# A change to a kernel

A Trainium2 kernel in raw Bass. Each change is traced through the code before it is run; then its result is given, and at the end why.

## The inputs

The reference program's inputs, by name, type and shape:

~~~text
L0_attn_x: float32 [8, 512, 128]
L0_attn_wq: float32 [128, 128]
L0_attn_bq: float32 [128]
L0_attn_wk: float32 [128, 128]
L0_attn_bk: float32 [128]
L0_attn_wv: float32 [128, 128]
L0_attn_bv: float32 [128]
L0_attn_wp: float32 [128, 128]
L0_attn_bp: float32 [128]
L0_ffn_weight: float32 [128, 128]
L0_ffn_bias: float32 [128]
~~~

## The kernel

This version passes the check below. Parts that the changes do not touch are left out, as marked.

~~~python
from contextlib import ExitStack
import numpy as np
import concourse.bass as bass
from concourse import mybir
F32 = mybir.dt.float32
F32R = mybir.dt.float32r
BF16 = mybir.dt.bfloat16
U32 = mybir.dt.uint32
ALU = mybir.AluOpType
ACT = mybir.ActivationFunctionType
X = mybir.AxisListType.X
P = 128
# ... lines 13 to 16 left out
N_HEAD = 16
# ... lines 18 to 21 left out
def build_layer(nc, x, proj_wT, ffn_w, bias_cols, bias_rows, tables, out):
    B, T, C = x.shape
    H, D = N_HEAD, C // N_HEAD
    NT = T // P
    NP = H // 2
    NG = H // 4
    SLOTS = 10
    NB = C // BLOCK
    VW = 32
    assert C == P and D == 8 and NT == 4 and NG == 4 and B % 2 == 0
    q_dram = nc.dram_tensor("q_parts", (2, P, T), F32).ap()
    k_dram = nc.dram_tensor("k_parts", (2, P, T), F32).ap()
    with ExitStack() as ctx:
# ... lines 35 to 38 left out
        def sem(name):
            return ctx.enter_context(nc.semaphore(name))
# ... lines 41 to 47 left out
        WQ, WQS, WK, WKS, WV, WO = range(6)
# ... lines 49 to 56 left out
        xT = sb("xT", [P, T])
        rot_a = sb("rot_a", [P, 2, T])
        rot_b = sb("rot_b", [P, 2, T])
        part_hi = sb("part_hi", [P, 2, T], F32R)
        qs = [sb(f"qs{i}", [P, NP, T], F32R) for i in range(2)]
        ks = [sb(f"ks{i}", [P, NP, 2, T], F32R) for i in range(2)]
        val = [sb(f"val{i}", [P, NT, H, VW]) for i in range(2)]
        negmax = sb("negmax", [P, 2, 2, 2, NT])
        maxrow = sb("maxrow", [16, 2, P], F32R)
        prob = [sb(f"prob{i}", [P, SLOTS, T]) for i in range(2)]
        y_raw = sb("y_raw", [P, 2, T])
        rden = sb("rden", [P, NT, 4])
        y_tok = sb("y_tok", [P, NT, H, D])
# ... lines 70 to 86 left out
        max_ps = [ps(f"max_ps{i}", [P, 2, T]) for i in range(2)]
        exp_ps = [ps(f"exp_ps{i}", [P, T]) for i in range(2)]
        val_ps = ps("val_ps", [P, T])
        misc = ps("misc", [P, T])
        const_in = sem("const_in")
# ... lines 92 to 98 stand in the diff
        stored = sem("stored")
        cleared_k = sem("cleared_k")
        cleared = sem("cleared")
        ones_set = sem("ones_set")
        masks_cast = sem("masks_cast")
        fw_step = sem("fw_step")
        misc_full = sem("misc_full")
        misc_free = sem("misc_free")
        rotated = sem("rotated")
        hi_done = sem("hi_done")
        lo_done = sem("lo_done")
        max_full = sem("max_full")
        max_done = sem("max_done")
        exp_full = sem("exp_full")
# ... lines 113 to 139 left out
        rstd2_done = sem("rstd2_done")
        nmr2_done = sem("nmr2_done")
        x2_done = sem("x2_done")
        block = ctx.enter_context(nc.Block())
        x_tiles = x.rearrange("b (i p) c -> b p i c", p=P)
# ... lines 145 to 176 stand in the diff
        def load_x(sp, f, use=None):
            if use is not None:
# ... lines 179 to 200 stand in the diff
                    part = r // 2 if which == 0 else r % 2
                    src = dram[part, 64 * s:64 * s + 64, :].rearrange("(p d) t -> d p t", d=D)
                    if which == 0:
                        sp.dma_start(qs[par][rows, :, :].bitcast(F32), src).then_inc(q_stacked, 16)
                    else:
                        sp.dma_start(ks[par][rows, :, s, :].bitcast(F32), src).then_inc(k_stacked, 16)
                if which == 0:
                    m = 64 * s + 32
                    sp.dma_start(qs[par][m:m + 1, :, :].bitcast(F32),
                                 ks[par][m + 8:m + 9, :, s, :].bitcast(F32)).then_inc(q_stacked, 16)
        def store(sp, b):
            sp.wait_ge(x2_done, b + 1)
            sp.dma_start(out_tiles[b], x2[:, :, :]).then_inc(stored, 16)
        @block.sync
        def _(sp):
            load_x(sp, 0)
            sp.dma_start(tab[:, :], tables).then_inc(const_in, 16)
            sp.dma_start(wT[:, :, :], proj_wT).then_inc(const_in, 16)
            sp.dma_start(bcol[:, :], bias_cols).then_inc(const_in, 16)
# ... lines 220 to 244 stand in the diff
        @block.tensor
        def _(pe):
            def transposes(use, src, width=P):
                pe.wait_ge(misc_free, use)
                for i in range(NT):
# ... lines 250 to 252 left out
            def turn_x(f, use):
                pe.wait_ge(x_loaded, 16 * (f + 1))
                pe.wait_ge(misc_free, use) if not (isinstance(use, int) and use == 0) else None
                for i in range(NT):
                    last = nc.tensor.transpose(misc[:, i * P:(i + 1) * P], x_in[:, i, :], ident)
                    if i == NT - 2:
                        pass
                last.then_inc(misc_full, 1)
            def project_front(use, w):
                pe.wait_ge(misc_free, use)
                nc.tensor.matmul(misc[:, :], wT[:, w, :], xT[:, :], start=True, stop=True).then_inc(misc_full, 1)
            def project_values(f, use):
                pe.wait_ge(misc_free, use)
                for i in range(NT):
                    last = nc.tensor.matmul(misc[:, i * P:(i + 1) * P], xT[:, i * P:(i + 1) * P],
                                            wT[:, WV, :], start=True, stop=True)
                last.then_inc(misc_full, 1)
            def score_unit(b, g, u, par):
                n = 5 * NG * b + 5 * g + u
# ... lines 272 to 278 stand in the diff
                bank = max_ps[u % 2] if g % 2 == 0 else max_ps[1 - u % 2]
                for j in range(2):
                    if u < 2:
                        parts = [(2 * u + j, 3, 0)]
                    elif u < 4:
# ... lines 284 to 286 left out
                    for c, i, at in parts:
                        p, s = head(g, c)
                        width = (i + 1) * P
                        nc.tensor.matmul(bank[:, j, at:at + width], qs[par][:, p, i * P:width],
                                         ks[par][:, p, s, 0:width], start=True, stop=False,
                                         skip_group_check=True)
                        last = nc.tensor.matmul(bank[:, j, at + width - P:at + width], ident_bf[:, :],
                                                causal_bf[:, :], start=False, stop=True,
                                                skip_group_check=True)
                last.then_inc(max_full, 1)
            def softmax_bank(b, g, k, par):
# ... lines 298 to 304 stand in the diff
                elif k < 8:
                    parts = [(k - 4, 3, 0), (k - 4, 1, P)]
                else:
                    parts = [(2 * (k - 8), 2, 0), (2 * (k - 8) + 1, 2, 2 * P)]
                for c, j, at in parts:
                    p, s = head(g, c)
                    last = nc.tensor.matmul(exp_ps[k % 2][:, at:at + T - j * P],
                                            ks[par][:, p, s, j * P:(j + 1) * P],
                                            qs[par][:, p, j * P:T], start=True, stop=True)
# ... lines 314 to 320 stand in the diff
                    if j == 0:
                        pr = prob[g % 2][:, c, :]
                    elif j == 1:
                        pr = prob[g % 2][:, 4 + c, P:T]
                    elif j == 3:
# ... lines 326 to 328 left out
                    last = nc.tensor.matmul(val_ps[32 * c:32 * c + VW, j * P:T],
                                            val[par][:, j, 4 * g + c, :], pr, start=j == 0, stop=j == 2,
# ... lines 331 to 333 left out
            def turn_max(b, g, use):
                pe.wait_ge(max_done, 5 * (NG * b + g + 1))
# ... lines 336 to 338 left out
            def turn_y(b, g, use):
                pe.wait_ge(y_copied, NG * b + g + 1)
# ... lines 341 to 362 left out
                                    ident).then_inc(misc_full, 1)
            pe.wait_ge(const_in, 16 * N_CONST)
            turn_x(0, 0)
            project_front(1, WQ)
            project_front(2, WQS)
# ... lines 368 to 373 stand in the diff
                score_unit(0, 0, u, 0)
# ... lines 375 to 383 stand in the diff
                        if k % 2 == 0:
                            if g < 2:
                                score_unit(b, g + 2, k // 2, par)
                            elif not last:
                                score_unit(b + 1, g - 2, k // 2, 1 - par)
                        if k in (0, 2, 4, 6) and not (first and g == 0):
                            j = (0, 1, 3, 2)[k // 2]
                            if g == 0:
# ... lines 392 to 420 stand in the diff
                            if (g, k) == (1, 2):
                                project_out(misc_at(g, k))
                            if (g, k) == (3, 1):
                                turn_xd(b - 1, misc_at(g, k))
                            if (g, k) == (3, 4):
# ... lines 426 to 436 stand in the diff
            turn_y_back(B - 1, TAIL["y_back"])
            project_out(TAIL["project"])
            turn_xd(B - 1, TAIL["xd"])
            linear(B - 1, TAIL["linear"])
        @block.scalar
        def _(act):
            def copy_misc(use, dst, src=None):
                act.wait_ge(misc_full, use + 1)
                nc.scalar.activation(dst, misc[:, :] if src is None else src, ACT.Copy).then_inc(misc_free, 1)
            def copy_xT(f, use):
                act.wait_ge(misc_full, use + 1)
# ... lines 448 to 460 stand in the diff
                act.wait_ge(misc_free, use + 1)
                for s in range(2):
                    act.dma_start(qs_now[0][64 * s + 32:64 * s + 33, 2 * g:2 * g + 2, :].bitcast(F32),
                                  maxrow[8 * s:8 * s + 8, g % 2, :].bitcast(F32)).then_inc(maxrow_in, 16)
            qs_now = [None]
# ... lines 466 to 472 stand in the diff
            def copy_y(b, g):
                n = NG * b + g
                act.wait_ge(val_full, n + 1)
                nc.scalar.activation(y_raw[:, g % 2, :], val_ps[:, :], ACT.Copy).then_inc(y_copied, 1)
            def norm(b, which, dst, src, ready, done):
                act.wait_ge(ready, b + 1)
                for i in range(NT):
                    last = nc.scalar.activation(dst[:, i, :], src[:, i, :], ACT.Identity,
# ... lines 481 to 497 stand in the diff
                            else:
                                max_rows(b + 1, 0, misc_at(g, k))
                        if k == 7 and not (first and g == 0):
                            if g == 0:
# ... lines 502 to 514 stand in the diff
                            if (g, k) == (1, 7):
                                norm(b - 1, 0, x1, x1, nmr1_done, x1_done)
# ... lines 517 to 532 stand in the diff
            copy_misc(TAIL["xd"], backT[:, :])
            act.wait_ge(stored, 16 * (B - 1))
            norm(B - 1, 1, x2, x2, nmr2_done, x2_done)
        @block.vector
        def _(dve):
# ... lines 538 to 545 stand in the diff
                                       ALU.add, ALU.mult).then_inc(misc_free, 1)
# ... lines 547 to 553 stand in the diff
                V.tensor_tensor(val[par][:, :, :, 0:D],
                                misc[:, :].rearrange("p (i h d) -> p i h d", i=NT, d=D), bias,
                                ALU.add).then_inc(misc_free, 1)
            def row_maxima(b, g, u):
                n = 5 * NG * b + 5 * g + u
# ... lines 559 to 572 left out
            def norm_y(b, g, use):
                dve.wait_ge(misc_full, use + 1)
                src = misc[:, :].rearrange("p (i c w) -> p i c w", i=NT, w=VW)
                V.reciprocal(rden[:, :, :], src[:, :, :, D]).then_inc(rden_set, 1)
                dve.wait_ge(rden_set, NG * b + g + 1)
                r = rden[:, :, :].rearrange("p i (c a) -> p i c a", a=1).broadcast_to([P, NT, 4, D])
                V.tensor_tensor(y_tok[:, :, 4 * g:4 * g + 4, :], src[:, :, :, 0:D], r, ALU.mult)\
# ... lines 580 to 585 left out
            def moments(b, use, which, h, st_done, mv_done):
                dve.wait_ge(misc_free, use + 1)
                for i in range(NT):
                    last = V.bn_stats(stats[:, which, i, :], h[:, i, :])
                last.then_inc(st_done, 1)
                ready = b + 1 if isinstance(b, int) else dve.snap(b + 1)
                dve.wait_ge(ones_set, 1)
                dve.wait_ge(st_done, ready)
                for i in range(NT):
                    last = V.bn_aggr(mv[:, which, i, :], stats[:, which, i, :])
                last.then_inc(mv_done, 1)
            def shift(b, which, rstd_done, done):
                dve.wait_ge(rstd_done, b + 1)
                V.scalar_tensor_tensor(nmr[:, which, :], mv[:, which, :, 0], -1.0, rstd[:, which, :],
# ... lines 600 to 621 left out
            def quantize_weights():
                amx, scl, inv = fw_s[:, 0, :], fw_s[:, 1, :], fw_s[:, 2, :]
                a, m, r, o = (fw_t[:, i, :, :] for i in range(4))
                def spread(v):
                    return v.rearrange("p (n a) -> p n a", a=1).broadcast_to([P, NB, BLOCK])
                def step(n, ins):
                    ins.then_inc(fw_step, 1)
                    dve.wait_ge(fw_step, n)
                step(1, V.tensor_reduce(amx, fw[:, :, :], X, ALU.max, apply_absolute_value=True))
                step(2, V.tensor_scalar(scl, amx, 1.0 / FP6_MAX, SCALE_FLOOR, ALU.mult, ALU.max))
                step(3, V.reciprocal(inv, scl))
                step(4, V.tensor_tensor(a, fw[:, :, :], spread(inv), ALU.mult))
                step(5, V.tensor_scalar(m.bitcast(U32), a.bitcast(U32), EXPONENT_BITS, None, ALU.bitwise_and))
                step(6, V.tensor_scalar(m, m, 1.0, None, ALU.max))
                step(7, V.scalar_tensor_tensor(r, m, MAGIC, a, ALU.mult, ALU.add))
                step(8, V.scalar_tensor_tensor(r, m, -MAGIC, r, ALU.mult, ALU.add))
                step(9, V.scalar_tensor_tensor(o, m, MAGIC_ODD, a, ALU.mult, ALU.add))
                step(10, V.scalar_tensor_tensor(o, m, -MAGIC_ODD, o, ALU.mult, ALU.add))
                step(11, V.tensor_tensor(o, o, r, ALU.min))
                step(12, V.tensor_tensor(o, o, spread(scl), ALU.mult))
            V.memset(ks[0][:, :, :, :].bitcast(F32), 0.0).then_inc(cleared_k, 1)
            dve.wait_ge(const_in, 16 * N_CONST)
            rotate_part(0, 1, 0, 0)
            rotate_part(0, 2, 0, 1)
            rotate_part(0, 3, 1, 0)
            rotate_part(0, 4, 1, 1)
            dve.wait_ge(cleared_k, 1)
            for s in range(2):
# ... lines 650 to 663 stand in the diff
                            if g < 2:
# ... lines 665 to 686 stand in the diff
                            if (g, k) == (1, 3):
                                moments(b - 1, misc_at(1, 2), 0, x1, st1_done, mv1_done)
                            if (g, k) == (1, 6):
                                shift(b - 1, 0, rstd1_done, nmr1_done)
                            if (g, k) == (1, 9):
                                block_scales(b - 1)
                            if (g, k) == (2, 3):
                                magic(b - 1)
                            if (g, k) == (2, 9):
                                lower(b - 1)
                            if (g, k) == (3, 4):
                                add_residual(b - 1, misc_at(g, k), x2, x1_bias, x1b_done)
                            if (g, k) == (3, 5):
# ... lines 700 to 710 stand in the diff
            shift(B - 1, 0, rstd1_done, nmr1_done)
            block_scales(B - 1)
            magic(B - 1)
            lower(B - 1)
# ... lines 715 to 718 left out
        def _(gp):
            G = nc.gpsimd
            ready_reg = gp.alloc_register("mask_ready")
            def rotate_sum(f, which, use):
                gp.wait_ge(misc_free, use + 1)
                G.tensor_tensor(rot_a[:, which, :], rot_a[:, which, :], rot_b[:, which, :], ALU.add)\
                    .then_inc(rotated, 1)
            def split_lo(f, which):
                gp.wait_ge(hi_done, 2 * f + 1 + which)
                G.tensor_tensor(rot_b[:, which, :], rot_a[:, which, :], part_hi[:, which, :].bitcast(F32),
                                ALU.subtract).then_inc(lo_done, 1)
            def mask(b, g, m):
                n = NG * SLOTS * b + SLOTS * g
                ready = n + 2 * m + 2
                if not isinstance(n, int):
                    gp.reg_mov(ready_reg, ready)
                    ready = gp.snap(ready_reg)
                gp.wait_ge(masks_cast, 2)
                gp.wait_ge(exp_done, ready)
                pr = prob[g % 2]
                if m < 2:
                    at, pattern = pr[:, 2 * m:2 * m + 2, 0:P], [[0, 2], [1, P]]
                elif m < 4:
                    at, pattern = pr[:, 2 * m:2 * m + 2, 0:2 * P], [[0, 2], [0, 2], [1, P]]
                else:
                    at = pr[:, 8:10, :].rearrange("p j (w c) -> p (j w) c", c=2 * P)[:, :, 0:P]
                    pattern = [[0, 4], [1, P]]
                G.affine_select(out=at, in_=at, compare_op=ALU.is_ge, fill=0.0, base=0, pattern=pattern,
# ... lines 747 to 753 stand in the diff
            def deviation(b, which, ready, mid, done):
                gp.wait_ge(ready, b + 1)
                G.tensor_tensor(vpe[:, which, :], mv[:, which, :, 1], eps4[:, :], ALU.add).then_inc(mid, 1)
                gp.wait_ge(mid, b + 1)
                G.tensor_tensor(rstd[:, which, :], vpe[:, which, :], half4[:, :], ALU.pow).then_inc(done, 1)
            def over_scales(b):
                gp.wait_ge(mxi_done, b + 1)
                inv = mxi[:, :].rearrange("p (n a) -> p n a", a=1).broadcast_to([P, NT * NB, BLOCK])
                G.tensor_tensor(xq[:, :, :], x1[:, :, :].rearrange("p i (n c) -> p (i n) c", c=BLOCK), inv,
# ... lines 763 to 769 stand in the diff
            def round_add(b, odd):
                gp.wait_ge(mag_done, b + 1)
                G.tensor_tensor(rnd[:, odd, :, :], xq[:, :, :], mag[:, odd, :, :], ALU.add).then_inc(add_done, 1)
            def round_sub(b, odd):
                gp.wait_ge(add_done, 2 * b + 1 + odd)
                G.tensor_tensor(rnd[:, odd, :, :], rnd[:, odd, :, :], mag[:, odd, :, :], ALU.subtract)\
                    .then_inc(rnd_done if odd else even_done, 1)
            def dequantize(b):
                gp.wait_ge(min_done, b + 1)
                s = mxs[:, :].rearrange("p (n a) -> p n a", a=1).broadcast_to([P, NT * NB, BLOCK])
                G.tensor_tensor(rnd[:, 1, :, :], rnd[:, 0, :, :], s, ALU.mult).then_inc(xd_done, 1)
# ... lines 781 to 786 stand in the diff
            rotate_sum(0, 0, 2)
# ... lines 788 to 817 stand in the diff
                            if (g, k) == (1, 4):
                                deviation(b - 1, 0, mv1_done, vpe1_done, rstd1_done)
                            if (g, k) == (2, 0):
                                over_scales(b - 1)
                            if (g, k) == (2, 1):
                                bias_x1(b - 1)
                            if (g, k) == (2, 4):
                                round_add(b - 1, 0)
                            if (g, k) == (2, 5):
                                round_add(b - 1, 1)
                            if (g, k) == (2, 6):
                                round_sub(b - 1, 0)
                            if (g, k) == (2, 8):
                                round_sub(b - 1, 1)
                            if (g, k) == (3, 0):
# ... lines 833 to 843 stand in the diff
            bias_x1(B - 1)
            round_add(B - 1, 0)
            round_add(B - 1, 1)
            round_sub(B - 1, 0)
# ... lines 848 to 850 left out
def constants(T, C):
    D = C // N_HEAD
    half = D // 2
    i = np.arange(half, dtype=np.float32)
    theta = (np.float32(1.0) / np.power(np.float32(10000.0), np.float32(2.0) * i / np.float32(D))).astype(np.float32)
    angle = np.arange(T, dtype=np.float32)[:, None] * theta[None, :]
    c, s = np.cos(angle).astype(np.float32), np.sin(angle).astype(np.float32)
    d = np.arange(C) % D
# ... lines 859 to 863 left out
def kernel(L0_attn_x, L0_attn_wq, L0_attn_bq, L0_attn_wk, L0_attn_bk, L0_attn_wv, L0_attn_bv, L0_attn_wp,
# ... lines 865 to 868 left out
    B, T, C = x.shape
    D = C // N_HEAD
    o = np.arange(C)
    order = ((o % 64) // D * 2 + o // 64) * D + o % D
# ... lines 873 to 875 left out
    proj = np.ascontiguousarray(np.stack(
        [wq[order].T, wq[swapped].T, wk[order].T, wk[swapped].T, wv.T, wp.T], axis=1))
    cols = np.ascontiguousarray(np.stack([bq[order], bq[swapped], bk[order], bk[swapped]], axis=1))
    rows = np.ascontiguousarray(np.broadcast_to(
        np.stack([np.asarray(L0_attn_bv), np.asarray(L0_attn_bp), np.asarray(L0_ffn_bias)])[None], (P, 3, C)))
# ... lines 881 to 889 left out
~~~

## The check

Each version is built for the chip and then run in the instruction-level simulator with its race detector on. The run must end, and the outputs must be finite and agree with the reference within bounds. A version can fail by a data race, a semaphore race, a deadlock, NaN or inf, wrong values, a read of memory that it has not written, or a refusal by the build. The simulator fills memory that was never written with NaN and refuses most reads of bytes that still belong to an earlier tile.

## Change 1, to the kernel above

~~~diff
--- before.py
+++ after.py
@@ -92,7 +92,7 @@
         fw_in = sem("fw_in")
         x_loaded = sem("x_loaded")
         res_loaded = sem("res_loaded")
-        parts_out = sem("parts_out")
+        parts_out = [sem("q_parts_out"), sem("k_parts_out")]
         q_stacked = sem("q_stacked")
         k_stacked = sem("k_stacked")
         maxrow_in = sem("maxrow_in")
@@ -145,32 +145,34 @@
         out_tiles = out.rearrange("b (i p) c -> b p i c", p=P)
         EXP_SCALE = float(np.float32(1.0 / np.sqrt(D)))
         N_CONST = 5
-        N_PARTS = 4
-        MISC = [((0, 0), "xT"), ((0, 1), "q"), ((0, 2), "max"), ((0, 3), "q_swap"), ((0, 4), "k"),
-                ((0, 5), "k_swap"), ((0, 7), "v"), ((0, 8), "y"),
+        MISC = [((0, 1), "max"), ((0, 7), "v"), ((0, 8), "y"),
                 ((1, 0), "y_back"), ((1, 1), "max"), ((1, 2), "project"), ((1, 9), "y"),
-                ((2, 1), "max"), ((2, 9), "y"),
+                ((2, 1), "max"), ((2, 2), "xT"), ((2, 4), "q"), ((2, 5), "q_swap"), ((2, 7), "k"),
+                ((2, 8), "k_swap"), ((2, 9), "y"),
                 ((3, 1), "xd"), ((3, 2), "max"), ((3, 4), "linear"), ((3, 9), "y")]
-        FRONT = ["xT", "q", "q_swap", "k", "k_swap", "v"]
+        FRONT = ["xT", "q", "q_swap", "k", "k_swap"]
         BACK = ["y_back", "project", "xd", "linear"]
-        N_BEFORE = len(FRONT) + 1
-        def misc_order(first, last):
+        N_BEFORE = 2 * len(FRONT) + 2
+        def misc_order(b):
+            first, last, ahead = is_at(b, 0), is_at(b, B - 1), not (is_at(b, B - 1) or is_at(b, B - 2))
             order = []
             for (g, k), what in MISC:
-                if last and (what in FRONT or (what == "max" and g == NG - 1)):
+                if what in FRONT and not ahead or last and (what == "v" or what == "max" and g == NG - 1):
                     continue
-                if first and (what in BACK or (what == "y" and g == 0)):
+                if first and (what in BACK or what == "y" and g == 0):
                     if what == "y_back":
                         order.append(((1, 0), "weights"))
                     continue
                 order.append(((g, k), what))
             return order
-        N_FIRST = len(misc_order(True, False))
-        N_EACH = len(MISC)
-        def misc_use(b, first, last, g, k):
-            at = [place for place, _ in misc_order(first, last)].index((g, k))
-            return N_BEFORE + at if first else N_BEFORE + N_FIRST + N_EACH * (b - 1) + at
-        N_ALL = N_BEFORE + N_FIRST + N_EACH * (B - 2) + len(misc_order(False, True))
+        def is_at(b, n):
+            return isinstance(b, int) and b == n
+        def misc_use(b, g, k):
+            at = [place for place, _ in misc_order(b)].index((g, k))
+            if isinstance(b, int):
+                return N_BEFORE + sum(len(misc_order(a)) for a in range(b)) + at
+            return N_BEFORE + len(misc_order(0)) + len(MISC) * (b - 1) + at
+        N_ALL = N_BEFORE + sum(len(misc_order(b)) for b in range(B))
         TAIL = {"y": N_ALL, "y_back": N_ALL + 1, "project": N_ALL + 2, "xd": N_ALL + 3, "linear": N_ALL + 4}
         def head(g, c):
             return 2 * g + c // 2, c % 2
@@ -179,22 +181,25 @@
                 sp.wait_ge(misc_full, use + 1)
             sp.dma_start(x_in[:, :, :], x_tiles[f]).then_inc(x_loaded, 16)
         def load_residual(sp, b):
-            if not (isinstance(b, int) and b == 0):
+            if not (is_at(b, 0)):
                 sp.wait_ge(mv1_done, b)
             sp.dma_start(x_res[:, :, :], x_tiles[b]).then_inc(res_loaded, 16)
+        def write_parts(sp, f, which):
+            dram = (q_dram, k_dram)[which]
+            if is_at(f, 1):
+                sp.wait_ge((q_stacked, k_stacked)[which], (160, 128)[which])
+            sp.wait_ge(lo_done, 2 * f + 1 + which)
+            sp.dma_start(dram[0], part_hi[:, which, :].bitcast(F32)).then_inc(parts_out[which], 16)
+            sp.dma_start(dram[1], rot_b[:, which, :]).then_inc(parts_out[which], 16)
         def stack(sp, f, par, which):
             dram = (q_dram, k_dram)[which]
-            used = NG * SLOTS * (f - 1)
-            arrived = 16 * (N_PARTS * f + 2 * (which + 1))
-            sp.wait_ge(lo_done, 2 * f + 1 + which)
-            sp.dma_start(dram[0], part_hi[:, which, :].bitcast(F32)).then_inc(parts_out, 16)
-            sp.dma_start(dram[1], rot_b[:, which, :]).then_inc(parts_out, 16)
-            if isinstance(f, int) and f < 2:
-                sp.wait_ge(cleared_k, 1)
-                sp.wait_ge(cleared, 3 if f == 0 else 6)
-            else:
-                sp.wait_ge(exp_full, used)
-            sp.wait_ge(parts_out, arrived)
+            if which == 0:
+                if isinstance(f, int) and f < 2:
+                    sp.wait_ge(cleared_k, 1)
+                    sp.wait_ge(cleared, 3 if f == 0 else 7)
+                else:
+                    sp.wait_ge(exp_full, NG * SLOTS * (f - 1))
+            sp.wait_ge(parts_out[which], 32 * (f + 1))
             for s in range(2):
                 for r in range(4):
                     rows = slice(64 * s + 8 * r, 64 * s + 8 * r + 8)
@@ -220,25 +225,29 @@
             sp.dma_start(brow[:, :, :], bias_rows).then_inc(const_in, 16)
             sp.dma_start(fw[:, :, :], ffn_w.rearrange("o (n c) -> o n c", c=BLOCK)).then_inc(const_in, 16)
             load_x(sp, 1, 0)
-            stack(sp, 0, 0, 0)
-            stack(sp, 0, 0, 1)
-            def body(b, par, first=False, last=False, two_ahead=True):
-                if not last:
+            for which in range(2):
+                write_parts(sp, 0, which)
+                stack(sp, 0, 0, which)
+            write_parts(sp, 1, 0)
+            write_parts(sp, 1, 1)
+            def body(b, par):
+                if not is_at(b, B - 1):
                     stack(sp, b + 1, 1 - par, 0)
                     stack(sp, b + 1, 1 - par, 1)
-                if not first:
+                if not is_at(b, 0):
                     load_residual(sp, b - 1)
-                if two_ahead:
-                    load_x(sp, b + 2, misc_use(b, first, last, 0, 0))
-                if not first:
+                if not (is_at(b, B - 1) or is_at(b, B - 2)):
+                    load_x(sp, b + 2, misc_use(b, 0, 1) - 1)
+                    write_parts(sp, b + 2, 0)
+                    write_parts(sp, b + 2, 1)
+                if not is_at(b, 0):
                     store(sp, b - 1)
-            body(0, 0, first=True)
+            body(0, 0)
             with sp.Fori(1, B - 3, 2) as i:
                 body(i, 1)
                 body(i + 1, 0)
-            body(B - 3, 1, two_ahead=True)
-            body(B - 2, 0, two_ahead=False)
-            body(B - 1, 1, last=True, two_ahead=False)
+            for b in range(B - 3, B):
+                body(b, b % 2)
             load_residual(sp, B - 1)
             store(sp, B - 1)
             sp.wait_ge(stored, 16 * B)
@@ -272,7 +281,7 @@
                 if u == 0:
                     pe.wait_ge(q_stacked, 160 * (b + 1))
                     pe.wait_ge(k_stacked, 128 * (b + 1))
-                if isinstance(b, int) and b == 0 and g == 0 and u < 2:
+                if is_at(b, 0) and g == 0 and u < 2:
                     pass
                 else:
                     pe.wait_ge(max_done, n - 1)
@@ -298,7 +307,7 @@
                 n = NG * SLOTS * b + SLOTS * g + k
                 if k == 0:
                     pe.wait_ge(maxrow_in, 32 * (NG * b + g + 1))
-                if not (isinstance(b, int) and b == 0 and g == 0 and k < 2):
+                if not (is_at(b, 0) and g == 0 and k < 2):
                     pe.wait_ge(exp_done, n - 1)
                 if k < 4:
                     parts = [(k, 0, 0)]
@@ -314,7 +323,7 @@
                 last.then_inc(exp_full, 1)
             def value_part(b, g, j, par):
                 n = NG * b + g
-                if j == 0 and not (isinstance(b, int) and b == 0 and g == 0):
+                if j == 0 and not (is_at(b, 0) and g == 0):
                     pe.wait_ge(y_copied, n)
                 pe.wait_ge(masked, 5 * n + (2, 4, 5, 4)[j])
                 for c in range(4):
@@ -368,6 +377,11 @@
             project_front(3, WK)
             project_front(4, WKS)
             project_values(0, 5)
+            turn_x(1, 6)
+            project_front(7, WQ)
+            project_front(8, WQS)
+            project_front(9, WK)
+            project_front(10, WKS)
             pe.wait_ge(masks_cast, 2)
             pe.wait_ge(ones_set, 1)
             for u in range(5):
@@ -375,9 +389,10 @@
             turn_max(0, 0, N_BEFORE - 1)
             for u in range(5):
                 score_unit(0, 1, u, 0)
-            def body(b, par, first=False, last=False):
+            def body(b, par):
+                first, last, ahead = is_at(b, 0), is_at(b, B - 1), not (is_at(b, B - 1) or is_at(b, B - 2))
                 def misc_at(g, k):
-                    return misc_use(b, first, last, g, k)
+                    return misc_use(b, g, k)
                 for g in range(NG):
                     for k in range(SLOTS):
                         softmax_bank(b, g, k, par)
@@ -392,29 +407,29 @@
                                 value_part(b - 1, NG - 1, j, 1 - par)
                             else:
                                 value_part(b, g - 1, j, par)
-                        if ((g, k), "max") in misc_order(first, last):
+                        if ((g, k), "max") in misc_order(b):
                             if g < 3:
                                 turn_max(b, g + 1, misc_at(g, k))
                             else:
                                 turn_max(b + 1, 0, misc_at(g, k))
-                        if ((g, k), "y") in misc_order(first, last):
+                        if ((g, k), "y") in misc_order(b):
                             if g == 0:
                                 turn_y(b - 1, NG - 1, misc_at(g, k))
                             else:
                                 turn_y(b, g - 1, misc_at(g, k))
-                        if not last:
-                            if (g, k) == (0, 0):
-                                turn_x(b + 1, misc_at(g, k))
-                            if (g, k) == (0, 1):
+                        if ahead:
+                            if (g, k) == (2, 2):
+                                turn_x(b + 2, misc_at(g, k))
+                            if (g, k) == (2, 4):
                                 project_front(misc_at(g, k), WQ)
-                            if (g, k) == (0, 3):
+                            if (g, k) == (2, 5):
                                 project_front(misc_at(g, k), WQS)
-                            if (g, k) == (0, 4):
+                            if (g, k) == (2, 7):
                                 project_front(misc_at(g, k), WK)
-                            if (g, k) == (0, 5):
+                            if (g, k) == (2, 8):
                                 project_front(misc_at(g, k), WKS)
-                            if (g, k) == (0, 7):
-                                project_values(b + 1, misc_at(g, k))
+                        if (g, k) == (0, 7) and not last:
+                            project_values(b + 1, misc_at(g, k))
                         if not first:
                             if (g, k) == (1, 0):
                                 turn_y_back(b - 1, misc_at(g, k))
@@ -426,11 +441,12 @@
                                 linear(b - 1, misc_at(g, k))
                         elif (g, k) == (1, 0):
                             turn_weights(misc_at(g, k))
-            body(0, 0, first=True)
-            with pe.Fori(1, B - 1, 2) as i:
+            body(0, 0)
+            with pe.Fori(1, B - 3, 2) as i:
                 body(i, 1)
                 body(i + 1, 0)
-            body(B - 1, 1, last=True)
+            for b in range(B - 3, B):
+                body(b, b % 2)
             for j in (0, 1, 3, 2):
                 value_part(B - 1, NG - 1, j, 1)
             turn_y(B - 1, NG - 1, TAIL["y"])
@@ -448,13 +464,13 @@
                 nc.scalar.activation(xT[:, :], misc[:, :], ACT.Copy).then_inc(misc_free, 1)
             def split_hi(f, which):
                 act.wait_ge(rotated, 2 * f + 1 + which)
-                if not (isinstance(f, int) and f == 0):
-                    act.wait_ge(parts_out, 16 * N_PARTS * f)
+                if not (is_at(f, 0)):
+                    act.wait_ge(parts_out[which], 32 * f)
                 nc.scalar.activation(part_hi[:, which, :], rot_a[:, which, :], ACT.Copy).then_inc(hi_done, 1)
             def max_rows(b, g, use):
                 n = NG * b + g
                 act.wait_ge(misc_full, use + 1)
-                if not (isinstance(b, int) and b == 0 and g == 0):
+                if not (is_at(b, 0) and g == 0):
                     act.wait_ge(maxrow_in, 32 * n)
                 nc.scalar.activation(maxrow[:, g % 2, :], misc[0:16, 0:P], ACT.Copy)\
                     .then_inc(misc_free, 1)
@@ -466,7 +482,7 @@
             def exponentials(b, g, k):
                 n = NG * SLOTS * b + SLOTS * g + k
                 act.wait_ge(exp_full, n + 1)
-                if k == 0 and not (isinstance(b, int) and b == 0 and g < 2):
+                if k == 0 and not (is_at(b, 0) and g < 2):
                     act.wait_ge(val_full, NG * b + g - 1)
                 nc.scalar.activation(prob[g % 2][:, k, :], exp_ps[k % 2][:, :], ACT.Exp,
                                      scale=EXP_SCALE).then_inc(exp_done, 1)
@@ -481,17 +497,21 @@
                                                 bias=nmr[:, which, i:i + 1], scale=rstd[:, which, i:i + 1])
                 last.then_inc(done, 1)
             copy_xT(0, 0)
+            copy_xT(1, 6)
             split_hi(0, 0)
             split_hi(0, 1)
+            split_hi(1, 0)
+            split_hi(1, 1)
             qs_now[0] = qs[0]
             max_rows(0, 0, N_BEFORE - 1)
-            def body(b, par, first=False, last=False):
+            def body(b, par):
+                first, last, ahead = is_at(b, 0), is_at(b, B - 1), not (is_at(b, B - 1) or is_at(b, B - 2))
                 def misc_at(g, k):
-                    return misc_use(b, first, last, g, k)
+                    return misc_use(b, g, k)
                 for g in range(NG):
                     for k in range(SLOTS):
                         exponentials(b, g, k)
-                        if ((g, k), "max") in misc_order(first, last):
+                        if ((g, k), "max") in misc_order(b):
                             qs_now[0] = qs[par] if g < 3 else qs[1 - par]
                             if g < 3:
                                 max_rows(b, g + 1, misc_at(g, k))
@@ -502,13 +522,13 @@
                                 copy_y(b - 1, NG - 1)
                             else:
                                 copy_y(b, g - 1)
-                        if not last:
-                            if (g, k) == (0, 0):
-                                copy_xT(b + 1, misc_at(0, 0))
-                            if (g, k) == (0, 6):
-                                split_hi(b + 1, 0)
-                            if (g, k) == (0, 9):
-                                split_hi(b + 1, 1)
+                        if ahead:
+                            if (g, k) == (2, 2):
+                                copy_xT(b + 2, misc_at(g, k))
+                            if (g, k) == (3, 3):
+                                split_hi(b + 2, 0)
+                            if (g, k) == (3, 4):
+                                split_hi(b + 2, 1)
                         if not first:
                             if (g, k) == (1, 0):
                                 copy_misc(misc_at(1, 0), backT[:, :])
@@ -517,16 +537,17 @@
                             if (g, k) == (3, 1):
                                 copy_misc(misc_at(3, 1), backT[:, :])
                             if (g, k) == (3, 8):
-                                if not (isinstance(b, int) and b == 1):
+                                if not (is_at(b, 1)):
                                     act.wait_ge(stored, 16 * (b - 1))
                                 norm(b - 1, 1, x2, x2, nmr2_done, x2_done)
                         elif (g, k) == (1, 0):
                             copy_misc(misc_at(1, 0), fwT[:, :], misc[:, 0:P])
-            body(0, 0, first=True)
-            with act.Fori(1, B - 1, 2) as i:
+            body(0, 0)
+            with act.Fori(1, B - 3, 2) as i:
                 body(i, 1)
                 body(i + 1, 0)
-            body(B - 1, 1, last=True)
+            for b in range(B - 3, B):
+                body(b, b % 2)
             copy_y(B - 1, NG - 1)
             copy_misc(TAIL["y_back"], backT[:, :])
             norm(B - 1, 0, x1, x1, nmr1_done, x1_done)
@@ -538,8 +559,8 @@
             V = nc.vector
             def rotate_part(f, use, which, sine):
                 dve.wait_ge(misc_full, use + 1)
-                if not (isinstance(f, int) and f == 0):
-                    dve.wait_ge(lo_done, 2 * (f - 1) + 1 + which)
+                if not (is_at(f, 0)):
+                    dve.wait_ge(parts_out[which], 32 * f)
                 dst = (rot_b if sine else rot_a)[:, which, :]
                 w = 2 * which + sine
                 V.scalar_tensor_tensor(dst, misc[:, :], bcol[:, w:w + 1], sin if sine else cos,
@@ -547,7 +568,7 @@
             def set_values(f, use, par):
                 dve.wait_ge(misc_full, use + 1)
                 if isinstance(f, int) and f < 2:
-                    dve.wait_ge(cleared, 7)
+                    dve.wait_ge(cleared, 4)
                 else:
                     dve.wait_ge(val_full, NG * (f - 1))
                 bias = brow[:, 0, :].rearrange("p (a h d) -> p a h d", a=1, d=D).broadcast_to([P, NT, H, D])
@@ -650,14 +671,19 @@
                 last = V.memset(ks[0][64 * s + 32:64 * s + 33, :, s, :].bitcast(F32), 1.0)
             last.then_inc(ones_set, 1)
             set_values(0, 5, 0)
+            rotate_part(1, 7, 0, 0)
+            rotate_part(1, 8, 0, 1)
+            rotate_part(1, 9, 1, 0)
+            rotate_part(1, 10, 1, 1)
             for u in range(5):
                 row_maxima(0, 0, u)
+            quantize_weights()
             for u in range(5):
                 row_maxima(0, 1, u)
-            quantize_weights()
-            def body(b, par, first=False, last=False):
+            def body(b, par):
+                first, last, ahead = is_at(b, 0), is_at(b, B - 1), not (is_at(b, B - 1) or is_at(b, B - 2))
                 def misc_at(g, k):
-                    return misc_use(b, first, last, g, k)
+                    return misc_use(b, g, k)
                 for g in range(NG):
                     for k in range(SLOTS):
                         if k % 2 == 0:
@@ -665,22 +691,22 @@
                                 row_maxima(b, g + 2, k // 2)
                             elif not last:
                                 row_maxima(b + 1, g - 2, k // 2)
-                        if ((g, k), "y") in misc_order(first, last):
+                        if ((g, k), "y") in misc_order(b):
                             if g == 0:
                                 norm_y(b - 1, NG - 1, misc_at(g, k))
                             else:
                                 norm_y(b, g - 1, misc_at(g, k))
-                        if not last:
-                            if (g, k) == (0, 1):
-                                rotate_part(b + 1, misc_at(g, k), 0, 0)
-                            if (g, k) == (0, 3):
-                                rotate_part(b + 1, misc_at(g, k), 0, 1)
-                            if (g, k) == (0, 4):
-                                rotate_part(b + 1, misc_at(g, k), 1, 0)
-                            if (g, k) == (0, 5):
-                                rotate_part(b + 1, misc_at(g, k), 1, 1)
-                            if (g, k) == (0, 7):
-                                set_values(b + 1, misc_at(g, k), 1 - par)
+                        if ahead:
+                            if (g, k) == (2, 4):
+                                rotate_part(b + 2, misc_at(g, k), 0, 0)
+                            if (g, k) == (2, 5):
+                                rotate_part(b + 2, misc_at(g, k), 0, 1)
+                            if (g, k) == (2, 7):
+                                rotate_part(b + 2, misc_at(g, k), 1, 0)
+                            if (g, k) == (2, 8):
+                                rotate_part(b + 2, misc_at(g, k), 1, 1)
+                        if (g, k) == (0, 7) and not last:
+                            set_values(b + 1, misc_at(g, k), 1 - par)
                         if not first:
                             if (g, k) == (1, 2):
                                 add_residual(b - 1, misc_at(g, k), x1, x_res, xb_done)
@@ -700,11 +726,12 @@
                                 moments(b - 1, misc_at(3, 4), 1, x2, st2_done, mv2_done)
                             if (g, k) == (3, 8):
                                 shift(b - 1, 1, rstd2_done, nmr2_done)
-            body(0, 0, first=True)
-            with dve.Fori(1, B - 1, 2) as i:
+            body(0, 0)
+            with dve.Fori(1, B - 3, 2) as i:
                 body(i, 1)
                 body(i + 1, 0)
-            body(B - 1, 1, last=True)
+            for b in range(B - 3, B):
+                body(b, b % 2)
             norm_y(B - 1, NG - 1, TAIL["y"])
             add_residual(B - 1, TAIL["project"], x1, x_res, xb_done)
             moments(B - 1, TAIL["project"], 0, x1, st1_done, mv1_done)
@@ -747,7 +774,7 @@
                                 channel_multiplier=-1).then_inc(masked, 1)
             def bias_residual(b):
                 gp.wait_ge(res_loaded, 16 * (b + 1))
-                if not (isinstance(b, int) and b == 0):
+                if not (is_at(b, 0)):
                     gp.wait_ge(mv1_done, b)
                 bias = brow[:, 1, :].rearrange("p (a c) -> p a c", a=1).broadcast_to([P, NT, P])
                 G.tensor_tensor(x_res[:, :, :], x_res[:, :, :], bias, ALU.add).then_inc(xb_done, 1)
@@ -763,7 +790,7 @@
                                 ALU.mult).then_inc(xq_done, 1)
             def bias_x1(b):
                 gp.wait_ge(x1_done, b + 1)
-                if not (isinstance(b, int) and b == 0):
+                if not (is_at(b, 0)):
                     gp.wait_ge(mv2_done, b)
                 bias = brow[:, 2, :].rearrange("p (a c) -> p a c", a=1).broadcast_to([P, NT, P])
                 G.tensor_tensor(x1_bias[:, :, :], x1[:, :, :], bias, ALU.add).then_inc(x1b_done, 1)
@@ -781,6 +808,9 @@
             G.memset(qs[0][:, :, :].bitcast(F32), 0.0).then_inc(cleared, 1)
             G.memset(eps4[:, :], LN_EPS).then_inc(cleared, 1)
             G.memset(half4[:, :], -0.5).then_inc(cleared, 1)
+            for v in val:
+                last = G.memset(v[:, :, :, D:VW], 1.0)
+            last.then_inc(cleared, 1)
             gp.wait_ge(const_in, 16 * N_CONST)
             G.tensor_copy(ident_bf[:, :], ident).then_inc(masks_cast, 1)
             G.tensor_copy(causal_bf[:, :], causal).then_inc(masks_cast, 1)
@@ -788,30 +818,32 @@
             split_lo(0, 0)
             rotate_sum(0, 1, 4)
             split_lo(0, 1)
+            rotate_sum(1, 0, 8)
+            rotate_sum(1, 1, 10)
+            split_lo(1, 0)
+            split_lo(1, 1)
             G.memset(ks[1][:, :, :, :].bitcast(F32), 0.0).then_inc(cleared, 1)
-            gp.wait_ge(cleared, 4)
+            gp.wait_ge(cleared, 5)
             for s in range(2):
                 last = G.memset(ks[1][64 * s + 32:64 * s + 33, :, s, :].bitcast(F32), 1.0)
             last.then_inc(cleared, 1)
-            gp.wait_ge(cleared, 5)
+            gp.wait_ge(cleared, 6)
             G.memset(qs[1][:, :, :].bitcast(F32), 0.0).then_inc(cleared, 1)
-            for v in val:
-                last = G.memset(v[:, :, :, D:VW], 1.0)
-            last.then_inc(cleared, 1)
-            def body(b, par, first=False, last=False):
+            def body(b, par):
+                first, last, ahead = is_at(b, 0), is_at(b, B - 1), not (is_at(b, B - 1) or is_at(b, B - 2))
                 for g in range(NG):
                     for k in range(SLOTS):
                         if k % 2 == 1:
                             mask(b, g, k // 2)
-                        if not last:
-                            if (g, k) == (0, 4):
-                                rotate_sum(b + 1, 0, misc_use(b, first, last, 0, 3))
-                            if (g, k) == (0, 6):
-                                rotate_sum(b + 1, 1, misc_use(b, first, last, 0, 5))
-                            if (g, k) == (0, 7):
-                                split_lo(b + 1, 0)
-                            if (g, k) == (0, 9):
-                                split_lo(b + 1, 1)
+                        if ahead:
+                            if (g, k) == (3, 1):
+                                rotate_sum(b + 2, 0, misc_use(b, 2, 5))
+                            if (g, k) == (3, 2):
+                                rotate_sum(b + 2, 1, misc_use(b, 2, 8))
+                            if (g, k) == (3, 5):
+                                split_lo(b + 2, 0)
+                            if (g, k) == (3, 7):
+                                split_lo(b + 2, 1)
                         if not first:
                             if (g, k) == (1, 1):
                                 bias_residual(b - 1)
@@ -833,11 +865,12 @@
                                 dequantize(b - 1)
                             if (g, k) == (3, 6):
                                 deviation(b - 1, 1, mv2_done, vpe2_done, rstd2_done)
-            body(0, 0, first=True)
-            with gp.Fori(1, B - 1, 2) as i:
+            body(0, 0)
+            with gp.Fori(1, B - 3, 2) as i:
                 body(i, 1)
                 body(i + 1, 0)
-            body(B - 1, 1, last=True)
+            for b in range(B - 3, B):
+                body(b, b % 2)
             bias_residual(B - 1)
             deviation(B - 1, 0, mv1_done, vpe1_done, rstd1_done)
             over_scales(B - 1)
~~~

### Trace

1. Hunks in order.
- `parts_out` becomes two semaphores, q and k.
- `MISC`, `FRONT`, `N_BEFORE`, `misc_order` and `misc_use` are renumbered for the one PSUM bank `misc`, and `is_at` is new.
- `write_parts` is split out of `stack` (`part_hi`, `rot_b`, `q_dram`, `k_dram`). Clearing waits apply only for `which == 0`, with 7 in place of 6.
- The sync body writes parts two batches ahead.
- PE: the prologue gains batch 1's front, the front moves to (2,2)-(2,8) for `b + 2`, and v stays at (0,7) for `b + 1`.
- Scalar: `copy_xT` and `split_hi` move, with new `parts_out` waits.
- Vector: `rotate_part` waits on `parts_out`, `set_values` waits on `cleared` 4, and `quantize_weights` moves between row maxima.
- GpSimd: the `val` memsets come earlier, and `rotate_sum` and `split_lo` move.
- Every compute loop is now `Fori(1, B - 3, 2)` plus three unrolled bodies.

2. Does the misc numbering agree? Prologue: xT 0, q 1, q_swap 2, k 3, k_swap 4, v 5, xT 6, then 7, 8, 9, 10, and max at `N_BEFORE - 1` = 2·5+2-1 = 11. `MISC` has 3+4+7+4 = 18 entries. For b=0, project, xd, linear and the y at g=0 go, and y_back turns into weights, giving 14. A symbolic b uses 12+14+18(b-1)+at. The integer form at B-3 sums 14 and then 18s, the same number. Body B-2 drops the five front entries, and B-1 also drops v and the max at (3,2). The PE guards match: `if ahead:`, `(0, 7) and not last`, and `misc_order(b)` for max and y. Each place holds one use, so emission order equals list order. `is_at` is defined before `N_ALL` first calls `misc_order`.

3. Loop ranges: B is even, so i runs 1,3,...,B-5 and covers batches 1..B-4. The tail covers B-3, B-2 and B-1 with parity `b % 2` = 1, 0, 1, as `par` needs. In the loop b+2 ≤ B-2, so treating it as `ahead` is right.

4. Can the prologue deadlock? Scalar now puts `copy_xT(1, 6)` before `split_hi(0, 0)`. It needs misc_full 7, from `turn_x(1, 6)`, which waits misc_free 6 and x_loaded 32. The six frees are `copy_xT(0,0)`, four `rotate_part(0,..)` and `set_values(0,5,0)`. None waits on a split: `set_values` waits `cleared` 4, which GpSimd reaches before its first external wait. `load_x(sp, 1, 0)` precedes every `stack`. So split_hi(0,0) runs.

5. Vector `rotate_part(1, 7, 0, 0)` waits parts_out[0] ≥ 32. That needs `write_parts(0,0)`, then lo_done 1, then hi_done 1, then step 4. For k, `rotate_part(1, 9, 1, 0)` needs `write_parts(0,1)`, behind `stack(0,..,0)`, whose waits are cleared_k, cleared 3 and parts_out[0] 32. lo_done 2 needs misc_free 5 and hi_done 2. No edge leads back to batch 1's rotation.

6. Cleared counts: qs[0] 1, eps4 2, half4 3, val 4, ks[1] 5, its ones 6, qs[1] 7. GpSimd waits 5 before writing the ones and 6 after. `stack(0)` at 3 covers qs[0]. `stack(1)` at 7 covers ks[1] and qs[1], and the `which == 1` half follows it in sync's program order. Does 4 cover both val tiles? Only the last memset increments, but each Q7 core takes its instructions in order and completion needs all eight, as the Trainium skill's GPSIMD page states. PE sees this through set_values' misc_free.

7. Do scratch buffers survive? For batch f, `rotate_part` waits parts_out[which] ≥ 32f, both DMAs of each earlier batch. Those followed lo_done, so rot_a's readers are done and rot_b and part_hi are out. `split_hi` waits the same count. At f=2, in body 0 at (2,4), 64 is needed and the two prologue `write_parts` calls give it.

8. Could `write_parts` overwrite DRAM that `stack` still reads? The DMA page says queue order does not order two DMAs, so a semaphore is needed. For f=1, `sp.wait_ge((q_stacked, k_stacked)[which], (160, 128)[which])` matches 2·(4+1)·16 = 160 and 8·16 = 128. For f=b+2 there is no explicit wait. But PE at (2,0) of body b runs `score_unit(b + 1, 0, 0)`, which waits q_stacked 160(b+2) and k_stacked 128(b+2) before `turn_x(b + 2)` at (2,2). From there misc_full, rotation, rotated, hi_done and `sp.wait_ge(lo_done, 2 * f + 1 + which)` carry the order. b=0 works equally: PE waits 320 and 256 in body 0 before batch 2's front.

9. Can another batch's increments meet a semaphore wait? parts_out[which] grows for f+1 only after lo_done of f+1, hence after the scalar and vector waits at 32(f+1) and sync's own in `stack`. stack(1) adds to q_stacked only after sync itself saw 160, and to k_stacked after 128; later stacks wait exp_full 40(f-1), past PE's wait. x_loaded's third load waits misc_full ≥ 12, after turn_x(1) at 7.

10. Is xT right at v? Body b's `project_values(b + 1, ...)` at (0,7) reads xT, last filled by `copy_xT` for b+1 in body b-1 at (2,2), or use 6 for body 0. The next fill follows it by misc order. x_in for b+2 loads after misc_full reaches `misc_use(b, 0, 1)`, past the preceding turn_x.

11. Steady-state progress, body b. Sync issues stack(b+1) (exp_full 40b, parts_out 32(b+2), both earlier), load_residual, load_x, then blocks for split_lo at gp (3,5) and (3,7). Does anything before that need sync's later work? The store of b-1 needs scalar (3,8); scalar there waits stored 16(b-1), issued in body b-1. stack(b+2) is first needed in body b+1 at g=2. GpSimd (3,1) and (3,2) need misc_free from vector (2,5) and (2,8); scalar (3,3) and (3,4) need those sums; GpSimd (3,5) needs scalar (3,3). The order only moves forward.

12. Max moved from (0,2) to (0,1): `turn_max` waits max_done 5(4b+2). Group 1's maxima run in the previous body's g=3, or in the prologue after quantize_weights. PE's score_unit(0,1,u) waits only on max_done, so quantizing between delays but does not block; fw_step values stay 1 to 12.

13. Each tail stack has parts: body B-3 writes B-1's, and body B-2 stacks them. The stores cover B-3 in body B-2, B-2 in body B-1, then B-1. The inside of `add_residual` is left out and its waits on x2 cannot be seen; sync's store stays in the same body as before. Operands and engines are unchanged; `part_hi` remains F32R, written by the same activation.

14. Weighing: no fault was met. The riskiest new access is the DRAM rewrite of q_parts and k_parts for b+2, closed by PE's `pe.wait_ge(q_stacked, 160 * (b + 1))` and its k twin ahead of the front, with the explicit wait for f=1. The forecast is a pass, with some doubt left to unseen lines.

Verdict before the run: it passes the check (chance of passing: 86 in 100).

### Result

The version passed the check.

## Why change 1 passed

A near version failed with a data race:

~~~text
RaceCondition: Single-core race (core 0)
WRITE(rot_b) without proper synchronization with prior op READ(rot_b) that updates parts_out to 32, but this WRITE only waited on parts_out >= 0. The prior op is SDMA packets on HWDGE queue of SP (qSPDynamicHW) engines 0,1,2,3,4,5,6,7,8,9,10,11,12,13,14,15 (#8 on engine 0).
Prior Instruction I-62 :  SP DMACopy out=[dt.float32@q_parts_set+65536:[[512, 128], [1, 512]]] in=[dt.float32@rot_b_set:[[1024, 128], [1, 512]]] queue=qSPDynamicHW mode=Copy oob_is_err=True cce_op=AluOpType.bypass single_packet=False ant_dge_precooked=True  update:S[parts_out]+=16
[cut]
~~~

From that version to this one (the hunks that bear on the fault; 2 others are left out):

~~~diff
--- before.py
+++ after.py
@@ -93,5 +93,5 @@
         x_loaded = sem("x_loaded")
         res_loaded = sem("res_loaded")
-        parts_out = sem("parts_out")
+        parts_out = [sem("q_parts_out"), sem("k_parts_out")]
         q_stacked = sem("q_stacked")
         k_stacked = sem("k_stacked")
@@ -188,7 +187,9 @@
         def write_parts(sp, f, which):
             dram = (q_dram, k_dram)[which]
+            if is_at(f, 1):
+                sp.wait_ge((q_stacked, k_stacked)[which], (160, 128)[which])
             sp.wait_ge(lo_done, 2 * f + 1 + which)
-            sp.dma_start(dram[0], part_hi[:, which, :].bitcast(F32)).then_inc(parts_out, 16)
-            sp.dma_start(dram[1], rot_b[:, which, :]).then_inc(parts_out, 16)
+            sp.dma_start(dram[0], part_hi[:, which, :].bitcast(F32)).then_inc(parts_out[which], 16)
+            sp.dma_start(dram[1], rot_b[:, which, :]).then_inc(parts_out[which], 16)
         def stack(sp, f, par, which):
             dram = (q_dram, k_dram)[which]
@@ -199,5 +200,5 @@
                 else:
                     sp.wait_ge(exp_full, NG * SLOTS * (f - 1))
-            sp.wait_ge(parts_out, 16 * (N_PARTS * f + 2 * (which + 1)))
+            sp.wait_ge(parts_out[which], 32 * (f + 1))
             for s in range(2):
                 for r in range(4):
@@ -465,5 +466,5 @@
                 act.wait_ge(rotated, 2 * f + 1 + which)
                 if not (is_at(f, 0)):
-                    act.wait_ge(parts_out, 16 * N_PARTS * f)
+                    act.wait_ge(parts_out[which], 32 * f)
                 nc.scalar.activation(part_hi[:, which, :], rot_a[:, which, :], ACT.Copy).then_inc(hi_done, 1)
             def max_rows(b, g, use):
@@ -560,5 +561,5 @@
                 dve.wait_ge(misc_full, use + 1)
                 if not (is_at(f, 0)):
-                    dve.wait_ge(lo_done, 2 * (f - 1) + 1 + which)
+                    dve.wait_ge(parts_out[which], 32 * f)
                 dst = (rot_b if sine else rot_a)[:, which, :]
                 w = 2 * which + sine
~~~

The easiest place to break was scratch reuse: batch 1's front now runs in the prologue, while batch 0's DMAs to DRAM may still be reading `rot_b` and `part_hi`. `rotate_part` therefore waits `dve.wait_ge(parts_out[which], 32 * f)`, which only both DMAs of every earlier batch of that part can meet.

The near version waited on `lo_done` instead, which shows that `rot_b` was written, not that the DMA had read it out. Its message says so: a WRITE of `rot_b` against I-62, the SP copy from `rot_b_set` to `q_parts_set+65536`, which takes `parts_out` to 32, while the write "only waited on parts_out >= 0". The offset 65536 floats is the second half, `dram[1]`, so the pair is the q part; that the writer is batch 1's sine `rotate_part` is likely, as the message does not name it.

The split into two semaphores lets q's wait count q's DMAs alone. The DRAM rewrite for f=1 is held by the wait on 160 or 128; a run without only that wait was not run. The rule, that completion of a DMA is known from its full semaphore count, is the DMA skill page's; the missing order is the message's.

The trace in hindsight. Step 7 decided it, with step 8 for the DRAM side. The counts recompute: 32f for scratch, 160 = 10·16, 128 = 8·16, 18 entries in `MISC`, 14 for the first batch, `cleared` reaching 7. One clause is too wide: step 12 says that `score_unit(0, 1, u)` waits only on `max_done`, but under `if u == 0:` it also waits on `q_stacked` 160 and `k_stacked` 128, counts that `score_unit(0, 0, 0)` has already met, so the conclusion stands. Step 13 rested on left-out lines, the inside of `add_residual`; the pass settles that doubt for the simulator only. Step 6 concerns Q7 order behind one increment; the pass settles nothing about the chip there.

To carry over. When a producer stage is moved earlier across batches, check that each rewrite of a scratch buffer waits on the completion count of the DMA that reads it, per stream, not on the semaphore of the step that filled it.
